# A change to a kernel

A Trainium2 kernel in Tile. Each change is traced through the code before it is run; then its result is given, and at the end why.

## The inputs

From the reference program:

~~~python
kernel_name = 'mk_macaron_d1_jaxref_r2_6da5e8'
~~~

The reference program's inputs, by name, type and shape:

~~~text
L0_attn_x: float32 [8, 1024, 512]
L0_attn_Wq: float32 [512, 512]
L0_attn_bq: float32 [512]
L0_attn_Wk: float32 [512, 512]
L0_attn_bk: float32 [512]
L0_attn_Wv: float32 [512, 512]
L0_attn_bv: float32 [512]
L0_attn_Wo: float32 [512, 512]
L0_attn_bo: float32 [512]
L0_ffn_w_router: float32 [512, 32]
L0_ffn_w_gate: float32 [32, 512, 512]
L0_ffn_w_up: float32 [32, 512, 512]
L0_ffn_w_down: float32 [32, 512, 512]
~~~

## The kernel

This version passes the check below. Parts that the changes do not touch are left out, as marked.

~~~python
import math
from contextlib import ExitStack
import numpy as np
import concourse.bass as bass
import concourse.tile as tile
from concourse import mybir
from concourse._compat import with_exitstack
from concourse.bass_types import dram_disjoint_views
from concourse.masks import make_identity, make_upper_triangular
F32 = mybir.dt.float32
I32 = mybir.dt.int32
BF16 = mybir.dt.bfloat16
AF = mybir.ActivationFunctionType
ALU = mybir.AluOpType
AX = mybir.AxisListType
PSUM = bass.MemoryType.PSUM
DRAM = bass.MemoryType.DRAM
P = 128
NHEAD = 16
HD = 32
EPS = 1e-5
CAPACITY_FACTOR = 1.25
G = 8
WAIT, PE, DVE = "wait", "pe", "dve"
def at_once(steps):
    while True:
        try:
            next(steps)
        except StopIteration as end:
            return end.value
class Block:
    def __init__(self, nc, tc, T, D, E, F):
        self.nc, self.tc = nc, tc
        self.T, self.D, self.E, self.F = T, D, E, F
        self.NT, self.KD, self.KF = T // P, D // P, F // P
        self.C = int(math.ceil(CAPACITY_FACTOR * T / E))
        self.NB = -(-self.C // P)
# ... lines 38 to 43 stand in the diff
        make_identity(nc, self.ident)
        self.before = pool.tile([P, P], F32, name="before")
        make_upper_triangular(nc, self.before, val=1.0, diag=False)
        self.ones = pool.tile([P, P], F32, name="ones")
        nc.vector.memset(self.ones, 1.0)
        self.rev = pool.tile([P, G, self.E], F32, name="rev")
        nc.gpsimd.iota(
            self.rev, pattern=[[0, G], [-1, self.E]], base=self.E, channel_multiplier=0,
            allow_small_or_imprecise_dtypes=True,
        )
        self.token = pool.tile([P, self.NT], F32, name="token")
# ... lines 55 to 58 left out
        self.w_router = pool.tile([P, self.KD, self.E], F32, name="w_router")
        nc.sync.dma_start(self.w_router, w_router.rearrange("(k p) e -> p k e", p=P))
        self.fold = pool.tile([P, self.E], F32, name="fold")
        nc.vector.tensor_copy(self.fold, self.ident[:, 0 : self.E])
        for k in range(1, P // self.E):
            nc.vector.tensor_tensor(
                self.fold, self.fold, self.ident[:, k * self.E : (k + 1) * self.E], ALU.add
# ... lines 66 to 68 left out
    def stats(self, pool, mv, x):
        st = pool.tile([P, 6], F32, tag="bnst", bufs=4, name="st")
        self.nc.vector.bn_stats(st, x)
        self.nc.vector.bn_aggr(mv, st)
    def normalizing(self, pool, mv):
        nc, G = self.nc, mv.shape[1]
        r, n, r2, n2 = (
            pool.tile([P, G], F32, tag=name, name=name) for name in ("rstd", "nmr", "r2", "n2")
        )
        nc.vector.tensor_scalar(r, mv[:, :, 1], EPS, None, ALU.add)
        nc.gpsimd.tensor_tensor(r, r, self.power[:, 0:G], ALU.pow)
        yield WAIT, 2
        nc.vector.scalar_tensor_tensor(n, mv[:, :, 0], -1.0, r, ALU.mult, ALU.mult)
        nc.vector.tensor_scalar(r2, r, 0.5, 1.0, ALU.mult, ALU.add)
        nc.vector.tensor_scalar(n2, n, 0.5, None, ALU.mult)
        return r, n, r2, n2
    def normalize(self, h, x, by, j):
        r, n, _, _ = by
# ... lines 87 to 92 stand in the diff
            out, x, r2[at, j : j + 1], n2[at, j : j + 1], ALU.mult, ALU.add
        )
    def transposed(self, psum, tag, out, x):
# ... lines 96 to 108 stand in the diff
        for k in range(KD):
            nc.tensor.matmul(
                pl[k * E : (k + 1) * E, :], self.w_router[:, k, :], xT[:, k, :],
# ... lines 112 to 118 stand in the diff
        for j in range(4):
# ... lines 120 to 126 stand in the diff
        rev = self.rev[:, 0:G, :]
        def wide(name):
            return pool.tile([P, G, E], F32, tag=name, bufs=1, name=name)
        def narrow(name, dtype=F32):
            return pool.tile([P, G], dtype, tag=name, bufs=2, name=name)
        def over_e(x):
            return x.unsqueeze(2).to_broadcast([P, G, E])
        token = self.token[:, t0 : t0 + G]
        ex, oh = wide("ex"), wide("oh")
        mx, se, m = narrow("mx"), narrow("se"), narrow("m")
        row = pool.tile([P, G, 2], F32, tag="row", name="row")
        yield DVE, 1.5
        nc.vector.tensor_reduce(mx, lg, AX.X, ALU.max)
        nc.vector.tensor_tensor(ex, lg, over_e(mx), ALU.subtract)
        nc.scalar.activation(ex, ex, AF.Exp)
        nc.vector.tensor_tensor(lg, lg, over_e(mx), ALU.is_equal)
        nc.vector.tensor_tensor(lg, lg, rev, ALU.mult)
        yield DVE, 1.6
        nc.vector.tensor_reduce(m, lg, AX.X, ALU.max)
        nc.vector.tensor_tensor(oh, rev, over_e(m), ALU.is_equal)
        run = pool.tile([P, G + 1, E], F32, tag="run", bufs=2, name="run")
        nc.vector.tensor_copy(run[:, 0, :], carry)
        for j in range(G):
            nc.vector.tensor_tensor(run[:, j + 1, :], run[:, j, :], oh[:, j, :], ALU.add)
        yield WAIT, 1
        yield PE, 1.2
        pp = psum.tile([P, G, E], F32, tag=tag, name="pp")
        nc.tensor.matmul(
            pp.rearrange("p g e -> p (g e)"), self.before,
            oh.rearrange("p g e -> p (g e)"), start=True, stop=False,
        )
        nc.tensor.matmul(
            pp.rearrange("p g e -> p (g e)"), self.ones,
            run[:, 0:G, :].rearrange("p g e -> p (g e)"), start=False, stop=True,
        )
        nc.vector.tensor_tensor(lg, pp, oh, ALU.mult)
        yield DVE, 1.2
        nc.vector.tensor_reduce(se, ex, AX.X, ALU.add)
        nc.vector.reciprocal(se, se)
        nc.vector.tensor_scalar(row[:, :, 1], se, 0.5, None, ALU.mult)
        nc.vector.tensor_copy(row[:, :, 0], token)
        pos, ok, s, u = narrow("pos"), narrow("ok"), narrow("s"), narrow("u")
        slot = narrow("slot", I32)
        nc.vector.tensor_reduce(pos, lg, AX.X, ALU.add)
        yield DVE, 2.0
        nc.vector.scalar_tensor_tensor(s, m, float(-P), pos, ALU.mult, ALU.add)
        for i in range(1, self.NB):
            nc.vector.tensor_scalar(
                u, pos, float(i * P), float((E - 1) * P), ALU.is_ge, ALU.mult
            )
            nc.vector.tensor_tensor(s, s, u, ALU.add)
        nc.vector.tensor_scalar(ok, pos, float(C), None, ALU.is_lt)
        nc.vector.tensor_scalar(s, s, float(E * P - self.NS), None, ALU.add)
        nc.vector.tensor_tensor(s, s, token, ALU.subtract)
# ... lines 181 to 191 left out
    def experts(self, table, src, dst, w_gate, w_up, w_down):
        nc, tc, C, KD, KF, D, E, T = self.nc, self.tc, self.C, self.KD, self.KF, self.D, self.E, self.T
        NB, n, half = self.NB, self.last, self.D // 2
        parts = [(i, min(P, C - i)) for i in range(0, C, P)]
        wide = dram_disjoint_views(dst, E * NB)
        with (
            tc.tile_pool(name="et", bufs=1) as tp,
            tc.tile_pool(name="ew", bufs=2) as wp,
            tc.tile_pool(name="ea", bufs=2) as ap,
            tc.tile_pool(name="eps", bufs=2, space=PSUM) as ps,
        ):
            R = NB * E
            rows = tp.tile([R, P, 2], F32, name="slots")
            nc.sync.dma_start(rows, table[0 : self.NS, :].rearrange("(r s) c -> r s c", s=P))
            nc.vector.tensor_copy(rows[R - E : R, n:P, :], rows[R - E : R, 0:n, :])
            at = [tp.tile([P, R], F32, name=f"at{i}") for i in range(2)]
            for i in range(2):
                pt = ps.tile([P, R], F32, tag="tp", name="pt")
# ... lines 210 to 220 left out
            for e in range(E):
# ... lines 222 to 227 left out
                mv = ap.tile([P, NB, 2], F32, tag="mv", name="mv")
# ... lines 229 to 236 left out
                by = at_once(self.normalizing(ap, mv))
# ... lines 238 to 242 left out
                rest = ap.tile([P, half], F32, tag="rest", name="rest")
# ... lines 244 to 249 left out
                for k in range(KD):
                    tp_ = ps.tile([P, C], F32, tag="tp", name="tp")
                    for i, (a, m) in enumerate(parts):
                        nc.tensor.transpose(
                            tp_[:, a : a + m], b[:m, i, k * P : (k + 1) * P],
                            self.ident[:m, :m],
# ... lines 256 to 258 left out
                for f in range(KF):
                    gp = ps.tile([P, C], F32, tag="gp", name="gp")
                    up = ps.tile([P, C], F32, tag="up", name="up")
                    for acc, w in ((gp, wg), (up, wu)):
                        for k in range(KD):
                            nc.tensor.matmul(
                                acc, w[:, k, f * P : (f + 1) * P], bT[:, k, :],
                                start=(k == 0), stop=(k == KD - 1),
# ... lines 267 to 269 left out
                    nc.vector.tensor_tensor(a[:, f, :], sg, up, ALU.mult)
                for i in range(NB):
                    yp = ps.tile([P, D], F32, tag="yp", name="yp")
                    ys = ap.tile([P, D], F32, tag="ys", bufs=3, name="ys")
                    gate = gates[:, i * E + e : i * E + e + 1]
                    index = go[:, i * E + e : i * E + e + 1]
                    to = wide[e * NB + i]
                    if i < NB - 1:
# ... lines 278 to 282 left out
                        nc.vector.scalar_tensor_tensor(
                            ys, yp, gate, x[:, i, :], ALU.mult, ALU.add
                        )
                    else:
                        for f in range(KF):
                            for c in range(2):
                                nc.tensor.matmul(
                                    yp[c * n : (c + 1) * n, 0:half], a[:, f, i * P : C],
                                    wd[:, f, c * half : (c + 1) * half],
                                    start=(f == 0), stop=(f == KF - 1),
                                )
                        ys = ys[:, 0:half]
                        nc.vector.scalar_tensor_tensor(
                            ys, yp[:, 0:half], gate, rest, ALU.mult, ALU.add
                        )
                        to = to.rearrange("t (c d) -> (t c) d", c=2)
                    nc.gpsimd.indirect_dma_start(
                        out=to, out_offset=bass.IndirectOffsetOnAxis(ap=index, axis=0),
                        in_=ys, in_offset=None, bounds_check=to.shape[0] - 1, oob_is_err=False,
                    )
class Attention:
    SLOTS = 16
    def __init__(self, s, L, B, x1, x2, out, table, inverse, zero, weights, biases, cos, sin):
        self.s, self.nc, self.tc = s, s.nc, s.tc
        self.L, self.B, self.LT, self.KD = L, B, L // P, s.KD
        self.x1, self.x2, self.out, self.table, self.carry = x1, x2, out, table, zero
# ... lines 309 to 320 stand in the diff
        self.advance(entry)
    def queue(self, entry):
        self.tasks.insert(sum(other[3] <= entry[3] for other in self.tasks), entry)
    def product(self):
        if entry := self.ready(PE):
            self.tasks.remove(entry)
            self.queue(entry)
            self.advance(entry)
    def advance(self, entry):
        try:
            kind, n = next(entry[0])
        except StopIteration:
            self.tasks.remove(entry)
            return
        entry[1:3] = (kind, self.now + n) if kind == WAIT else (kind, n)
    def ready(self, kind):
        for entry in self.tasks:
# ... lines 338 to 345 stand in the diff
                    self.advance(entry)
                elif entry[1] == DVE and self.credit >= entry[2]:
                    self.credit -= entry[2]
                    self.advance(entry)
                else:
                    break
    def finish(self):
        while self.tasks:
            self.now += 1
            self.step(100)
            while self.ready(PE):
                self.product()
    def group(self):
        try:
# ... lines 360 to 392 stand in the diff
        with (
            tc.tile_pool(name="bw", bufs=1) as wp,
            tc.tile_pool(name="b", bufs=2) as pool,
            tc.tile_pool(name="bps", bufs=1, space=PSUM) as psum,
        ):
# ... lines 398 to 403 stand in the diff
                self.load_qk(0, 0)
                for f in self.project(0, 0):
                    at_once(f())
                    self.now += 1
                    self.step(100)
                self.finish()
# ... lines 410 to 462 stand in the diff
        nc, s, KD, L = self.nc, self.s, self.KD, self.L
        D = s.D
        bq, bk, bv, bo = self.biases
        self.cs = wp.tile([P, L], F32, name="cs")
        self.sn = wp.tile([P, L], F32, name="sn")
        nc.sync.dma_start(self.cs, self.cos)
        nc.sync.dma_start(self.sn, self.sin)
        self.bias = wp.tile([P, 3, KD], F32, name="bias")
        for i, a in enumerate((bq, bk, bv)):
            nc.sync.dma_start(self.bias[:, i, :], a)
        self.scale = 1.0 / math.sqrt(HD)
        nc.vector.tensor_scalar(
            self.bias[:, 0, :], self.bias[:, 0, :], self.scale, None, ALU.mult
        )
        self.ident16 = wp.tile([P, P], BF16, name="ident16")
        nc.vector.tensor_copy(self.ident16, s.ident)
        self.ones16 = wp.tile([P, P], BF16, name="ones16")
        nc.vector.memset(self.ones16, 1.0)
# ... lines 481 to 489 stand in the diff
            nc.vector.tensor_copy(wide, self.bias[:, 2, k : k + 1].to_broadcast([P, P]))
            nc.tensor.matmul(
                pb, wide, self.w_vo[:, k, :], start=(k == 0), stop=(k == KD - 1)
            )
        nc.vector.tensor_tensor(bo_, bo_, pb, ALU.add)
        self.bo16 = wp.tile([P, D], BF16, name="bo16")
        nc.vector.memset(self.bo16, 0.0)
        piece = self.pool.tile([P, D], BF16, tag="piece", bufs=1, name="piece")
        for i in range(3):
            nc.vector.tensor_copy(piece, bo_)
# ... lines 500 to 515 stand in the diff
            x = pool.tile([P, D], F32, tag="xt", bufs=4, name="xt")
            nc.sync.dma_start(x, self.x1[t * P : (t + 1) * P, :])
            xs.append(x)
        yield WAIT, 1
        since = self.now
        mv = pool.tile([P, 4, 2], F32, tag="mv", name="mv")
        for j, x in enumerate(xs):
            yield DVE, 0.9
# ... lines 524 to 542 stand in the diff
        for which in range(2):
            self.nc.sync.dma_start(
                w[:, which, :, :],
                self.weights[which][:, c * P : (c + 1) * P].rearrange("(k p) e -> p k e", p=P),
            )
        self.w_qk[b, c] = w
    def project(self, b, c):
        nc, pool, KD = self.nc, self.pool, self.KD
        if b == self.B:
# ... lines 552 to 585 stand in the diff
            a, m, z = h * HD, h * HD + half, (h + 1) * HD
            nc.sync.dma_start(rot[a:m, :], raw[m:z, :])
            nc.sync.dma_start(rot[m:z, :], raw[a:m, :])
# ... lines 589 to 605 stand in the diff
                    if k == KD // 2:
                        yield
                    nc.tensor.matmul(
# ... lines 609 to 767 stand in the diff
                for c in range(KD):
# ... lines 769 to 781 stand in the diff
        yield DVE, 0.9
# ... lines 783 to 816 stand in the diff
    w_router, w_gate, w_up, w_down, cos, sin, out,
):
    nc = tc.nc
    B, L, D = x.shape
    E, _, F = w_gate.shape
    T = B * L
    s = Block(nc, tc, T, D, E, F)
    NT, NG = s.NT, s.NT // G
    dram = ctx.enter_context(tc.tile_pool(name="dram", bufs=1, space=DRAM))
    x1 = dram.tile([T, D], F32, name="x1")
    x2 = dram.tile([T, D], F32, name="x2")
    tables = [dram.tile([s.NS + T, 2], F32, name=f"table{i}") for i in range(2)]
    inverse = [dram.tile([P // HD, 512], F32, name=f"inverse{i}") for i in range(2)]
    const = ctx.enter_context(tc.tile_pool(name="const", bufs=1))
    s.constants(const, w_router)
    zero = const.tile([P, E], F32, name="zero")
    nc.vector.memset(zero, 0.0)
    xf = x.rearrange("b l d -> (b l) d")
    of = out.rearrange("b l d -> (b l) d")
    with (
        tc.tile_pool(name="a", bufs=3) as pool,
        tc.tile_pool(name="aps", bufs=6, space=PSUM) as psum,
    ):
        none = pool.tile([P, s.NS // P, 2], F32, tag="none", bufs=1, name="none")
        nc.vector.memset(none[:, :, 0], float(T))
        nc.vector.memset(none[:, :, 1], 0.0)
        for table in tables:
            nc.scalar.dma_start(
                table[0 : s.NS, :].rearrange("(p r) c -> p r c", p=P), none
            )
        views = dram_disjoint_views(tables[0], NT)
        carry = zero
        for g in range(NG):
            rows = slice(g * G * P, (g + 1) * G * P)
            xg = pool.tile([P, G, D], F32, tag="xg", name="xg")
            hg = pool.tile([P, G, D], F32, tag="hg", name="hg")
            mv = pool.tile([P, G, 2], F32, tag="mv", name="mv")
            nc.sync.dma_start(xg, xf[rows, :].rearrange("(j p) d -> p j d", p=P))
            for j in range(G):
                s.stats(pool, mv[:, j, :], xg[:, j, :])
            by = at_once(s.normalizing(pool, mv))
            for j in range(G):
                s.normalize(hg[:, j, :], xg[:, j, :], by, j)
                s.rest(xg[:, j, :], xg[:, j, :], by, j)
            nc.sync.dma_start(x1[rows, :].rearrange("(j p) d -> p j d", p=P), xg)
            lg = pool.tile([P, G, E], F32, tag="lg", name="lg")
            for j in range(0, G, 4):
                at_once(s.logits(
                    [hg[:, j + i, :] for i in range(4)], lg[:, j : j + 4, :], pool, psum, "ps"
                ))
            carry = at_once(s.route(g * G, lg, pool, psum, "ps", carry, views))
    s.experts(tables[0], xf, x1, w_gate, w_up, w_down)
    Attention(
        s, L, B, x1, x2, of, dram_disjoint_views(tables[1], NT), inverse, zero,
# ... lines 871 to 881 left out
def kernel(**inputs):
# ... lines 883 to 894 left out
    arrays, args = {}, {}
    for name, a in given.items():
        a = np.ascontiguousarray(a)
        arrays[f"in_{name}"] = a
        args[name] = nc.dram_tensor(
# ... lines 900 to 906 left out
~~~

## The check

Each version is built for the chip and then run in the instruction-level simulator with its race detector on. The run must end, and the outputs must be finite and agree with the reference within bounds. A version can fail by a data race, a semaphore race, a deadlock, NaN or inf, wrong values, a read of memory that it has not written, or a refusal by the build. The simulator fills memory that was never written with NaN and refuses most reads of bytes that still belong to an earlier tile. Tile gives a tile its slot at its first write; tiles of one tag take their slots in the order in which the code first writes them, while other ready work may be reordered; a deadlock over slots is found when the kernel is built. The race detector takes semaphore waits and drains, with what follows from them, as order. Queue order serves between TensorE's matmuls and transposes, except in the row-tile case below; on another engine it does not order a compute instruction's write after an earlier compute instruction's read, whatever the distance. It also counts as data races, when nothing orders them, two engines on one PSUM bank and 32-partition quadrant, reads included; two matmuls from different row tiles of one tiling mode into one bank and quadrant; and two Pool instructions in which different Q7 cores both read or both write the same 16 partitions, the cores being counted from each operand's start partition. A wait on an engine's compute instruction covers its earlier compute instructions. Most reads of SBUF or PSUM bytes last written under another tensor's name are refused, padding included.

## Change 1, to the kernel above

~~~diff
--- before.py
+++ after.py
@@ -38,6 +38,7 @@
         self.last = self.C - (self.NB - 1) * P
         assert E * self.NB <= P and self.last * 2 == P and D % 2 == 0
         self.NS = self.NB * E * P
+        self.copy = nc.scalar.copy
     def constants(self, pool, w_router):
         nc = self.nc
         self.ident = pool.tile([P, P], F32, name="ident")
@@ -87,6 +88,11 @@
         self.nc.scalar.activation(
             h, x, AF.Identity, bias=n[:, j : j + 1], scale=r[:, j : j + 1]
         )
+    def normalize_(self, h, x, by, j):
+        r, n, _, _ = by
+        self.nc.vector.tensor_scalar(
+            h, x, r[:, j : j + 1], n[:, j : j + 1], ALU.mult, ALU.add
+        )
     def rest(self, out, x, by, j, at=slice(0, P)):
         _, _, r2, n2 = by
         self.nc.vector.tensor_scalar(
@@ -96,13 +102,18 @@
         tp = psum.tile([P, self.KD, P], F32, tag=tag, name="tp")
         for k in range(self.KD):
             self.nc.tensor.transpose(tp[:, k, :], x[:, k * P : (k + 1) * P], self.ident)
-        self.nc.scalar.copy(out, tp)
+        self.copy(out, tp)
     def logits(self, hs, lg, pool, psum, tag, bufs=2):
         nc, E, KD = self.nc, self.E, self.KD
         xT = pool.tile([P, KD, 4 * P], F32, tag="xT", bufs=bufs, name="xT")
-        for j, h in enumerate(hs):
+        j = 0
+        for h in hs:
+            if isinstance(h, tuple):
+                yield h
+                continue
             yield PE, 0.6
             self.transposed(psum, tag, xT[:, :, j * P : (j + 1) * P], h)
+            j += 1
         yield WAIT, 1
         yield PE, 1.1
         pl = psum.tile([P, 4 * P], F32, tag=tag, name="pl")
@@ -112,7 +123,7 @@
                 start=True, stop=True,
             )
         parts = pool.tile([P, 4 * P], F32, tag="parts", bufs=1, name="parts")
-        nc.scalar.copy(parts, pl)
+        self.copy(parts, pl)
         yield WAIT, 1
         yield PE, 1.8
         lp = psum.tile([P, 4, E], F32, tag=tag, name="lp")
@@ -120,7 +131,7 @@
             nc.tensor.matmul(
                 lp[:, j, :], parts[:, j * P : (j + 1) * P], self.fold, start=True, stop=True
             )
-        nc.scalar.copy(lg, lp)
+        self.copy(lg, lp)
         yield WAIT, 1
     def route(self, t0, lg, pool, psum, tag, carry, table):
         nc, E, C, G = self.nc, self.E, self.C, lg.shape[1]
@@ -309,12 +320,12 @@
         self.inverse = inverse
         self.done = set()
         self.there = set()
-        self.using = False
+        self.routed = 0
         self.weights, self.biases, self.cos, self.sin = weights, biases, cos, sin
         self.tasks, self.behind, self.half, self.now = [], [], None, 0
         self.credit = 0.0
         self.hT, self.w_qk, self.qk, self.v, self.oT = ({} for _ in range(5))
-        self.mrow, self.xs, self.mv = ({} for _ in range(3))
+        self.mrow, self.over, self.mv, self.held = ({} for _ in range(4))
     def start(self, task, rank=2):
         entry = [task, None, 0, rank]
         self.queue(entry)
@@ -338,8 +349,8 @@
             if entry[1] == kind and (kind != WAIT or entry[2] <= self.now):
                 return entry
         return None
-    def step(self, share=1.8):
-        self.credit = min(self.credit + share, max(share, 2.7))
+    def step(self, share, most=2.4):
+        self.credit = min(self.credit + share, max(share, most))
         for entry in list(self.tasks):
             while entry in self.tasks:
                 if entry[1] == WAIT and entry[2] <= self.now:
@@ -360,33 +371,33 @@
             next(self.half)
         except StopIteration:
             self.half = None
-    def stage(self, tops, sums, fill, begin):
+    def stage(self, top, sum_, fill, begin, whole=False):
         for i in range(self.SLOTS):
             self.now += 1
-            if tops:
-                tops[i]()
+            prs = {}
+            self.phase(top, sum_, i, 0, prs)
             for rank, task in begin.get(i, ()):
                 self.start(task, rank)
-            self.step()
+            self.step(1.3 if top else 4)
             if self.half:
                 assert i not in fill
                 self.group()
             elif i in fill:
-                group, whole = fill[i]
-                self.half = group()
+                self.half = fill[i]()
                 self.group()
                 if whole:
                     self.group()
-            else:
+            self.phase(top, sum_, i, 2, prs)
+            self.last_sums()
+            if sum_:
+                self.behind.append((*sum_, i, prs))
+            if not self.half:
                 self.product()
-            behind, self.behind = self.behind, []
-            if sums:
-                sums[i]()
-            self.divides = False
-            for f in behind:
-                f()
-            if not self.half and not self.divides:
-                self.product()
+            self.step(0.9)
+    def last_sums(self):
+        for args in self.behind:
+            self.weighed(*args)
+        self.behind = []
     def run(self):
         nc, tc = self.nc, self.tc
         F, KD = mybir.EngineType, self.KD
@@ -398,6 +409,8 @@
             self.pool, self.psum = pool, psum
             self.constants(wp)
             with tc.manual_schedule(engines={F.PE, F.Activation, F.DVE, F.Pool}):
+                self.s.copy = nc.vector.tensor_copy
+                self.load(2)
                 for half in range(2):
                     self.start(self.prepare(0, half, 0))
                     self.finish()
@@ -410,53 +423,64 @@
                 units = [(b, c) for b in range(self.B) for c in range(KD)]
                 for i, (b, c) in enumerate(units):
                     self.stage(
-                        self.tops(b, c), self.sums(*units[i - 1]) if i else None,
-                        self.fill(b, c), self.begin(b, c),
+                        (b, c), units[i - 1] if i else None, self.fill(b, c), self.begin(b, c),
+                        whole=(i == 0),
                     )
                 b = self.B - 1
                 self.stage(
-                    None, self.sums(*units[-1]), {}, {1: [(2, self.finished(b - 1, 1))]}
+                    None, units[-1], dict(zip((9, 10, 11, 12), self.output(b, 0))),
+                    {14: [(2, self.finished(b, 0))]}, whole=True,
                 )
-                for f in self.behind:
-                    f()
+                self.last_sums()
+                for f in self.output(b, 1):
+                    at_once(f())
+                    self.now += 1
+                    self.step(100)
+                self.start(self.finished(b, 1))
                 self.finish()
-                self.load_o()
-                for half in range(2):
-                    for f in self.output(b, half):
-                        at_once(f())
-                    self.start(self.finished(b, half))
-                    self.finish()
+                self.s.copy = nc.scalar.copy
     def begin(self, b, c):
         tasks = {}
-        if c == 0:
-            tasks[2] = [(0, self.loaded(2))]
-            if b > 1:
-                tasks[1] = [(2, self.finished(b - 2, 1))]
         if c == 1:
-            tasks[6] = [(0, self.loaded(3))]
+            if b > 0:
+                tasks[2] = [(0, self.loaded(3))]
             if b + 1 < self.B:
-                tasks[0] = [(1, self.prepare(b + 1, 0, 3))]
+                tasks[3] = [(1, self.prepare(b + 1, 0, 3))]
         if c == 2:
             if b + 1 < self.B:
-                tasks[6] = [(1, self.prepare(b + 1, 1, 4))]
+                tasks[2] = [(1, self.prepare(b + 1, 1, 4))]
             if b > 0:
-                tasks[5] = [(1, self.finished(b - 1, 0))]
+                tasks[3] = [(2, self.finished(b - 1, 0))]
+        if c == 3:
+            if 0 < b < self.B - 1:
+                tasks[2] = [(0, self.loaded(2))]
+            if b > 0:
+                tasks[3] = [(2, self.finished(b - 1, 1))]
         return tasks
     def fill(self, b, c):
         qk = self.project(*self.following(b, c))
-        o = [self.output(b - 1, half) for half in range(2)] if b > 0 else [[], []]
+        if b == c == 0:
+            self.v_groups = self.values(0)
+            v, self.v_groups = self.v_groups[:7], self.v_groups[7:]
+            return dict(enumerate(qk + v))
         if c == 0:
-            self.v_groups = self.values(b)
-        v = self.v_groups
-        groups, begins, whole = (
-            (qk + v[:5], (1, 2, 4, 6, 8, 9, 11, 13, 15), (1, 8)),
-            (v[5:] + qk + o[0][:2], (1, 2, 4, 6, 8, 9, 11, 13, 15), (1, 8)),
-            (o[0][2:] + qk, (1, 3, 5, 7, 9, 11) if o[0] else (5, 7, 9, 11), ()),
-            (o[1][:2] + qk + o[1][2:], None, ()),
-        )[c]
+            v, self.v_groups = self.v_groups[:4], self.v_groups[4:]
+            return dict(zip((0, 2, 4, 6, 8, 10, 12, 14), qk + v))
+        first, others = [], []
+        if c == 1:
+            first = self.v_groups
+            self.o_groups = [f for half in range(2) for f in self.output(b - 1, half)] if b else []
+        elif self.o_groups:
+            first, self.o_groups = self.o_groups[:1], self.o_groups[1:]
         if c == 3:
-            begins = ((1, 3) if o[1] else ()) + ((5, 7, 9, 11) if qk else ()) + (13, 15)
-        return {i: (group, i in whole) for i, group in zip(begins, groups)}
+            if b + 1 < self.B:
+                self.v_groups = self.values(b + 1)
+                others, self.v_groups = self.v_groups[:3], self.v_groups[3:]
+        else:
+            others, self.o_groups = self.o_groups[:3], self.o_groups[3:]
+        return (
+            dict(zip((0,), first)) | dict(zip((2, 4, 8, 12), qk)) | dict(zip((6, 10, 14), others))
+        )
     def following(self, b, c):
         return (b, c + 1) if c + 1 < self.KD else (b + 1, 0)
     def constants(self, wp):
@@ -481,9 +505,10 @@
         self.pieces = [wp.tile([P, 4, 4, HD], BF16, name=f"pieces{i}") for i in range(2)]
         for t in self.pieces:
             nc.vector.memset(t, 0.0)
-        bo_ = self.pool.tile([P, D], F32, tag="o", bufs=1, name="bo")
+        self.junk = wp.tile([P, 512], F32, name="junk")
+        bo_ = self.pool.tile([P, D], F32, tag="oT", bufs=9, name="bo")
         nc.sync.dma_start(bo_, bo.partition_broadcast(P))
-        self.load_o()
+        self.load(3)
         pb = self.psum.tile([P, D], F32, tag="m", name="pb")
         for k in range(KD):
             wide = self.pool.tile([P, P], F32, tag="wide", name="wide")
@@ -500,16 +525,18 @@
             p = slice(i * 32, i * 32 + 1)
             nc.vector.tensor_copy(self.bo16[p, :], piece[p, :])
             nc.vector.tensor_tensor(bo_, bo_, piece, ALU.subtract)
-    def load(self, a):
+    def load(self, which):
         self.w_vo = self.pool.tile([P, self.KD, self.s.D], F32, tag="wvo", bufs=1, name="wvo")
-        self.nc.sync.dma_start(self.w_vo, a.rearrange("(k p) e -> p k e", p=P))
-    def load_o(self):
-        self.load(self.weights[3])
+        self.nc.sync.dma_start(
+            self.w_vo, self.weights[which].rearrange("(k p) e -> p k e", p=P)
+        )
     def loaded(self, which):
-        self.load(self.weights[which])
+        self.load(which)
         yield from ()
     def prepare(self, b, half, later):
         nc, s, pool, D = self.nc, self.s, self.pool, self.s.D
+        while half and (b, 0) not in self.there:
+            yield WAIT, 1
         xs = []
         for j in range(4):
             t = b * self.LT + half * 4 + j
@@ -524,19 +551,13 @@
             s.stats(pool, mv[:, j, :], x)
         yield DVE, 0.2
         by = yield from s.normalizing(pool, mv)
-        def row(j):
-            h = pool.tile([P, D], F32, tag="h", name="h")
-            s.normalize(h, xs[j], by, j)
-            return h
-        yield WAIT, 1
-        h = row(0)
         yield WAIT, max(1, later + since - self.now)
         self.hT[b, half] = hT = pool.tile([P, self.KD, 4 * P], F32, tag="hT", bufs=3, name="hT")
-        for j in range(4):
-            ahead = row(j + 1) if j < 3 else None
+        for j, x in enumerate(xs):
+            yield DVE, 0.5
+            s.normalize_(x, x, by, j)
             yield PE, 0.6
-            s.transposed(self.psum, "m", hT[:, :, j * P : (j + 1) * P], h)
-            h = ahead
+            s.transposed(self.psum, "m", hT[:, :, j * P : (j + 1) * P], x)
         self.there.add((b, half))
     def load_qk(self, b, c):
         w = self.pool.tile([P, 2, self.KD, P], F32, tag="wqk", name="wqk")
@@ -552,34 +573,33 @@
             return []
         self.load_qk(*self.following(b, c))
         w = self.w_qk[b, c]
-        self.qk[b, c] = dst = []
+        self.qk[b, c] = dst = {}
         work = []
-        for n in range(2):
-            for which in range(2):
-                def group(n=n, which=which):
-                    assert (b, n) in self.there, (b, n, self.now)
-                    if n == 0:
-                        name = "qk"[which]
-                        dst.append(pool.tile([P, self.L], F32, tag=name, bufs=3, name=name))
-                    acc = self.psum.tile([P, 512], F32, tag="m", name="pq")
-                    for k in range(KD):
-                        if k == KD // 2:
-                            yield
-                        nc.tensor.matmul(
-                            acc, w[:, which, k, :], self.hT[b, n][:, k, :],
-                            start=(k == 0), stop=(k == KD - 1),
-                        )
-                    self.start(self.rotated(dst[which], which, c, n, acc), rank=0)
-                work.append(group)
+        for which, n in ((0, 0), (1, 0), (1, 1), (0, 1)):
+            def group(n=n, which=which):
+                assert (b, n) in self.there, (b, c, n)
+                if n == 0:
+                    name = "qk"[which]
+                    dst[which] = pool.tile([P, self.L], F32, tag=name, bufs=3, name=name)
+                acc = self.psum.tile([P, 512], F32, tag="m", name="pq")
+                for k in range(KD):
+                    if k == KD // 2:
+                        yield
+                    nc.tensor.matmul(
+                        acc, w[:, which, k, :], self.hT[b, n][:, k, :],
+                        start=(k == 0), stop=(k == KD - 1),
+                    )
+                self.start(self.rotated(dst[which], b, c, which, n, acc), rank=0)
+            work.append(group)
         return work
-    def rotated(self, dst, which, c, n, acc):
+    def rotated(self, dst, b, c, which, n, acc):
         nc, pool = self.nc, self.pool
         cols = slice(n * 512, (n + 1) * 512)
         raw = pool.tile([P, 512], F32, tag="raw", name="raw")
         rot = pool.tile([P, 512], F32, tag="rot", name="rot")
-        nc.scalar.activation(
-            raw, acc, AF.Identity, bias=self.bias[:, which, c : c + 1],
-            scale=self.scale if which == 0 else 1.0,
+        nc.vector.tensor_scalar(
+            raw, acc, self.scale if which == 0 else 1.0, self.bias[:, which, c : c + 1],
+            ALU.mult, ALU.add,
         )
         half = HD // 2
         for h in range(P // HD):
@@ -589,17 +609,17 @@
         yield WAIT, 1
         nc.gpsimd.tensor_tensor(raw, raw, self.cs[:, cols], ALU.mult)
         yield WAIT, 1
-        yield DVE, 1.4
+        yield DVE, 1.3
         nc.vector.tensor_tensor(rot, rot, self.sn[:, cols], ALU.mult)
         nc.vector.tensor_tensor(dst[:, cols], raw, rot, ALU.add)
-        self.done.add((c, which, n))
+        self.done.add((b, c, which, n))
     def values(self, b):
         nc, KD, D, LT = self.nc, self.KD, self.s.D, self.LT
         self.v[b] = {}
         work = []
         for t in range(LT):
             def group(t=t):
-                self.v[b][t] = v = self.pool.tile([P, D], F32, tag="v", bufs=12, name="v")
+                v = self.pool.tile([P, D], F32, tag="v", bufs=12, name="v")
                 acc = self.psum.tile([P, D], F32, tag="m", name="pv")
                 hT, at = self.hT[b, t // 4], t % 4 * P
                 for k in range(KD):
@@ -609,159 +629,129 @@
                         acc, hT[:, k, at : at + P], self.w_vo[:, k, :],
                         start=(k == 0), stop=(k == KD - 1),
                     )
-                nc.scalar.copy(v, acc)
+                nc.vector.tensor_copy(v, acc)
+                self.v[b][t] = v
             work.append(group)
         return work
-    def scores(self, left, right, before=None):
-        nc = self.nc
-        scs = []
-        for pair in (0, 2):
-            sc = self.psum.tile([P, 2, 512], F32, tag="s", bufs=3, name="sc")
-            if before:
-                for i in range(2):
-                    before(sc[:, i, :], pair + i)
-            for i in range(2):
-                at = slice((pair + i) * HD, (pair + i + 1) * HD)
+    def phase(self, top, sum_, i, pair, prs):
+        nc, pool, psum = self.nc, self.pool, self.psum
+        other = 2 - pair
+        heads = [slice(h * HD, (h + 1) * HD) for h in range(4)]
+        if sum_:
+            q, k = self.qk[sum_][0], self.qk[sum_][1]
+            n, t = divmod(i, self.LT)
+            row = self.mrow[(*sum_, n)]
+            sb = psum.tile([P, 2, 512], F32, tag="sb", name="sb")
+            for h in range(2):
+                at = (other + h) * HD
                 nc.tensor.matmul(
-                    sc[:, i, :], left[at, :], right[at, :], start=not before, stop=True
+                    sb[:, h, :], self.ones16[at : at + 3, :], row[at : at + 3, :],
+                    start=True, stop=False,
                 )
-            scs.append((pair, sc))
-        return scs
-    def tops(self, b, c):
-        nc = self.nc
-        q, k = self.qk[b, c]
-        assert self.done == {(c, i, n) for i in range(2) for n in range(2)}, (b, c, self.done, self.tasks)
-        self.done.clear()
-        self.mrow[b, c] = {}
-        bursts = []
-        for g in range(2):
-            held = {}
-            for j in range(4):
-                for n in range(2):
-                    def burst(g=g, j=j, n=n, held=held):
-                        if j == n == 0:
-                            held["nm"] = self.pool.tile([P, 2, 4, 4], F32, tag="nm", name="nm")
-                        t = g * 4 + j
-                        scs = self.scores(
-                            q[:, t * P : (t + 1) * P], k[:, n * 512 : (n + 1) * 512]
-                        )
-                        for pair, sc in scs:
-                            nc.vector.tensor_reduce(
-                                held["nm"][:, n, j, pair : pair + 2], sc, AX.X, ALU.max,
-                                negate=True,
-                            )
-                        if j == 3 and n == 1:
-                            self.start(self.rows_of(b, c, g, held["nm"]), rank=0)
-                    bursts.append(burst)
-        return bursts
-    def rows_of(self, b, c, g, nm):
+        if top:
+            qa, ka = self.qk[top][0], self.qk[top][1]
+            g, rest = divmod(i, 8)
+            m, j = divmod(rest, 4)
+            assert {(*top, 0, g), (*top, 1, m)} <= self.done, (top, i, self.done, self.tasks)
+            if rest == pair == 0:
+                self.held = {
+                    name: pool.tile([P, 2, 4, 4], F32, tag=name, name=name)
+                    for name in ("nm", "se")
+                }
+            nm, se = (self.held[name] for name in ("nm", "se"))
+            sa = psum.tile([P, 2, 512], F32, tag="sa", bufs=2, name="sa")
+            for h in range(2):
+                at = heads[pair + h]
+                nc.tensor.matmul(
+                    sa[:, h, :], qa[at, (g * 4 + j) * P : (g * 4 + j + 1) * P],
+                    ka[at, m * 512 : (m + 1) * 512], start=True, stop=True,
+                )
+        if sum_:
+            for h in range(2):
+                at = heads[other + h]
+                nc.tensor.matmul(
+                    sb[:, h, :], k[at, t * P : (t + 1) * P], q[at, n * 512 : (n + 1) * 512],
+                    start=False, stop=True,
+                )
+            prs[other] = pr = pool.tile([P, 2, 512], F32, tag="pr", bufs=4, name="pr")
+            nc.scalar.activation(pr, sb, AF.Exp)
+        if top:
+            nc.vector.tensor_reduce(
+                nm[:, m, j, pair : pair + 2], sa, AX.X, ALU.max, negate=True
+            )
+            for h in range(pair, pair + 2):
+                nc.scalar.activation(
+                    self.junk, sa[:, h - pair, :], AF.Exp, bias=nm[:, m, j, h : h + 1],
+                    accum_out=se[:, m, j, h : h + 1],
+                )
+            if rest == 7 and pair == 2:
+                self.start(self.rows_of(*top, g, nm, se), rank=0)
+    def rows_of(self, b, c, g, nm, se):
         nc, pool = self.nc, self.pool
-        yield DVE, 1.2
+        yield WAIT, 1
+        yield DVE, 0.4
         m = pool.tile([P, 4, 4], F32, tag="top", name="top")
+        away = pool.tile([P, 2, 4, 4], F32, tag="away", name="away")
+        nc.vector.tensor_tensor(m, nm[:, 0, :, :], nm[:, 1, :, :], ALU.min)
+        for n in range(2):
+            nc.vector.tensor_tensor(away[:, n, :, :], m, nm[:, n, :, :], ALU.subtract)
+        nc.scalar.activation(away, away, AF.Exp)
+        yield WAIT, 1
+        yield DVE, 1.6
+        nc.vector.tensor_tensor(se, se, away, ALU.mult)
+        over = pool.tile([P, 4, 4], F32, tag="sum", name="sum")
+        nc.vector.tensor_tensor(over, se[:, 0, :, :], se[:, 1, :, :], ALU.add)
+        nc.vector.reciprocal(over, over)
         p = self.pieces[g]
-        nc.vector.tensor_tensor(m, nm[:, 0, :, :], nm[:, 1, :, :], ALU.min)
         for i in range(3):
             nc.vector.tensor_copy(p[:, :, :, i], m)
             if i < 2:
                 nc.vector.tensor_tensor(m, m, p[:, :, :, i], ALU.subtract)
         yield WAIT, 1
-        yield PE, 0.6
-        tp = self.psum.tile([P, 4, P], BF16, tag="m", name="tp16")
+        yield PE, 0.7
+        bank = self.psum.tile([P, 512], F32, tag="m", name="tp16")
+        tp = bank[:, 0:256].bitcast(BF16).rearrange("p (t q) -> p t q", t=4)
         for t in range(4):
             nc.tensor.transpose(
                 tp[:, t, :], p[:, t, :, :].rearrange("p h d -> p (h d)"), self.ident16
             )
-        self.mrow[b, c][g] = row = pool.tile([P, 512], BF16, tag="mrow", bufs=4, name="mrow")
-        nc.scalar.copy(row, tp.rearrange("p t q -> p (t q)"))
-    def sums(self, b, c):
-        nc, pool, LT = self.nc, self.pool, self.LT
-        q, k = self.qk[b, c]
-        bursts = []
-        self.oT[b, c] = {}
-        for n in range(2):
-            held = {}
-            for t in range(LT):
-                def burst(t=t, n=n, held=held):
-                    row = self.mrow[b, c][n]
-                    def shift(sc, h):
-                        at = h * HD
-                        nc.tensor.matmul(
-                            sc, self.ones16[at : at + 3, :], row[at : at + 3, :],
-                            start=True, stop=False,
-                        )
-                    scs = self.scores(
-                        k[:, t * P : (t + 1) * P], q[:, n * 512 : (n + 1) * 512], shift
-                    )
-                    prs = []
-                    for pair, sc in scs:
-                        pr = pool.tile([P, 2, 512], F32, tag="pr", bufs=6, name="pr")
-                        nc.scalar.activation(pr, sc, AF.Exp)
-                        prs.append(pr)
-                    self.behind.append(lambda: self.weighed(b, c, n, t, prs, held))
-                bursts.append(burst)
-        return bursts
-    def weighed(self, b, c, n, t, prs, held):
+        nc.tensor.transpose(
+            bank[0:16, 256:384], over.rearrange("p t h -> p (t h)"), self.s.ident
+        )
+        self.mrow[b, c, g] = row = pool.tile([P, 512], BF16, tag="mrow", bufs=4, name="mrow")
+        nc.vector.tensor_copy(row, tp.rearrange("p t q -> p (t q)"))
+        few = pool.tile([16, P], F32, tag="few", name="few")
+        nc.vector.tensor_copy(few, bank[0:16, 256:384])
+        kept = self.inverse[g]
+        nc.sync.dma_start(kept.rearrange("h (t q) -> t h q", q=P), few)
+        self.over[b, c, g] = d = pool.tile([P, 512], F32, tag="d", bufs=3, name="d")
+        for h in range(4):
+            nc.sync.dma_start(
+                d[h * HD : (h + 1) * HD, :], kept[h : h + 1, :].partition_broadcast(HD)
+            )
+    def weighed(self, b, c, i, prs):
         nc, LT = self.nc, self.LT
+        n, t = divmod(i, LT)
         if t == 0:
-            held["po"] = self.psum.tile([P, 512], F32, tag="po", name="po")
+            self.po = self.psum.tile([P, 512], F32, tag="po", name="po")
         for h in range(4):
             at = h * HD
             nc.tensor.matmul(
-                held["po"][at : at + HD, :], self.v[b][t][:, c * P + at : c * P + at + HD],
-                prs[h // 2][:, h % 2, :], start=(t == 0), stop=(t == LT - 1),
-            )
-        if t == 0:
-            held["acc"] = prs
-        elif t < LT - 1:
-            (a, b_), (p, q) = held["acc"], prs
-            nc.vector.tensor_tensor(a, a, p, ALU.add)
-            nc.vector.tensor_tensor(b_[:, 0, :], b_[:, 0, :], q[:, 0, :], ALU.add)
-            nc.gpsimd.tensor_tensor(b_[:, 1, :], b_[:, 1, :], q[:, 1, :], ALU.add)
-        else:
-            self.divides = True
-            self.start(self.divided(b, c, n, [held["acc"], prs], held["po"]))
-    def divided(self, b, c, n, parts, po):
-        nc, pool = self.nc, self.pool
-        den = self.psum.tile([P, 512], F32, tag="m", name="pd")
-        for i, prs in enumerate(parts):
-            for h in range(4):
-                at = h * HD
-                nc.tensor.matmul(
-                    den[at : at + HD, :], self.s.ones[:, 0:HD], prs[h // 2][:, h % 2, :],
-                    start=(i == 0), stop=(i == len(parts) - 1),
-                )
-        o = pool.tile([P, 512], F32, tag="o", bufs=1, name="o")
-        nc.scalar.copy(o, po)
-        d = pool.tile([P, 512], F32, tag="d", bufs=1, name="d")
-        nc.scalar.copy(d, den)
-        few = pool.tile([P, 16], F32, tag="few", bufs=1, name="few")
-        for h in range(4):
-            at = h * HD
-            nc.sync.dma_start(few[at : at + HD, :], d[at : at + 1, :])
-        yield WAIT, 2
-        yield DVE, 0.3
-        nc.vector.reciprocal(few, few)
-        nc.sync.dma_start(self.inverse[n].rearrange("h (p f) -> (h p) f", f=16), few)
-        for h in range(4):
-            at = h * HD
-            nc.sync.dma_start(
-                d[at : at + HD, :], self.inverse[n][h : h + 1, :].partition_broadcast(HD)
-            )
-        yield WAIT, 2
-        self.oT[b, c][n] = oT = pool.tile([P, 512], F32, tag="oT", bufs=9, name="oT")
-        nc.gpsimd.tensor_tensor(oT, o, d, ALU.mult)
+                self.po[at : at + HD, :], self.v[b][t][:, c * P + at : c * P + at + HD],
+                prs[h // 2 * 2][:, h % 2, :], start=(t == 0), stop=(t == LT - 1),
+            )
+        if t == LT - 1:
+            self.oT[b, c, n] = oT = self.pool.tile([P, 512], F32, tag="oT", bufs=9, name="oT")
+            nc.vector.tensor_tensor(oT, self.po, self.over[b, c, n], ALU.mult)
     def output(self, b, half):
         nc, pool, KD, D = self.nc, self.pool, self.KD, self.s.D
         work = []
         for j in range(4):
             def group(j=j):
                 if j == 0:
-                    assert not self.using
-                    self.using = True
                     self.mv[b, half] = pool.tile([P, 4, 2], F32, tag="mv3", name="mv3")
-                    self.xs[b, half] = []
                 t = b * self.LT + half * 4 + j
-                x = pool.tile([P, D], F32, tag="xr", bufs=4, name="xr")
+                x = pool.tile([P, D], F32, tag="xr", name="xr")
                 nc.sync.dma_start(x, self.x1[t * P : (t + 1) * P, :])
                 acc = self.psum.tile([P, D], F32, tag="m", name="px")
                 nc.tensor.matmul(acc, self.ones16, self.bo16, start=True, stop=False)
@@ -769,13 +759,12 @@
                     if c == KD // 2:
                         yield
                     nc.tensor.matmul(
-                        acc, self.oT[b, c][half][:, j * P : (j + 1) * P], self.w_vo[:, c, :],
+                        acc, self.oT[b, c, half][:, j * P : (j + 1) * P], self.w_vo[:, c, :],
                         start=False, stop=(c == KD - 1),
                     )
                 nc.vector.tensor_tensor(x, x, acc, ALU.add)
                 nc.sync.dma_start(self.x2[t * P : (t + 1) * P, :], x)
                 self.start(self.measured(self.mv[b, half][:, j, :], x), rank=1)
-                self.xs[b, half].append(x)
             work.append(group)
         return work
     def measured(self, mv, x):
@@ -783,34 +772,35 @@
         self.s.stats(self.pool, mv, x)
     def finished(self, b, half):
         nc, s, pool, D = self.nc, self.s, self.pool, self.s.D
-        xs = self.xs[b, half]
+        while self.routed < b * 2 + half:
+            yield WAIT, 1
         yield DVE, 0.2
         by = yield from s.normalizing(pool, self.mv[b, half])
-        t0 = b * self.LT + half * 4
-        def row(j):
-            h = pool.tile([P, D], F32, tag="h3", name="h3")
-            s.normalize(h, xs[j], by, j)
-            self.start(left(j))
-            return h
+        first = b * self.LT + half * 4
+        def fetch(j):
+            x = pool.tile([P, D], F32, tag="h3", bufs=3, name="h3")
+            nc.sync.dma_start(x, self.x2[(first + j) * P : (first + j + 1) * P, :])
+            return x
+        xs = [fetch(0)]
+        yield WAIT, 2
+        def rows():
+            for j in range(4):
+                if j < 3:
+                    xs.append(fetch(j + 1))
+                yield from left(j)
+                yield xs[j]
         def left(j):
-            yield WAIT, 1
-            yield DVE, 0.4
-            s.rest(xs[j], xs[j], by, j)
-            t = t0 + j
-            nc.sync.dma_start(self.out[t * P : (t + 1) * P, :], xs[j])
-            self.using = j < 3
-        def rows():
-            h = row(0)
-            for j in range(4):
-                ahead = row(j + 1) if j < 3 else None
-                yield h
-                h = ahead
-        yield WAIT, 1
-        lg = pool.tile([P, 4, s.E], F32, tag="lg", bufs=1, name="lg")
+            yield DVE, 1.0
+            rest = pool.tile([P, D], F32, tag="rs", name="rs")
+            s.rest(rest, xs[j], by, j)
+            nc.sync.dma_start(self.out[(first + j) * P : (first + j + 1) * P, :], rest)
+            s.normalize_(xs[j], xs[j], by, j)
+        lg = pool.tile([P, 4, s.E], F32, tag="lg", name="lg")
         yield from s.logits(rows(), lg, pool, self.psum, "m", bufs=1)
         self.carry = yield from s.route(
-            t0, lg, pool, self.psum, "m", self.carry, self.table
-        )
+            first, lg, pool, self.psum, "m", self.carry, self.table
+        )
+        self.routed += 1
 @with_exitstack
 def tile_macaron(
     ctx: ExitStack, tc: tile.TileContext, x, wqT, wkT, wvT, woT, bq, bk, bv, bo,
~~~

### Trace

1. Hunks in order.
- `self.copy`; `normalize_` on VectorE; `transposed` and `logits` use `self.copy`; `logits` passes tuples through.
- Attention: `routed`, `over`, `held`; `step(share, most)`.
- `stage` calls `phase` twice a slot, then `last_sums`, and steps 1.3 and 0.9.
- `run`, `begin`, `fill`: new order of groups, `load(which)` on tag `wvo`.
- `constants`: `junk`, `bo` on tag `oT`.
- `prepare`: normalizes `xt` in place.
- `project`: dict `dst`, order q0, k0, k1, q1; `rotated` on VectorE.
- `phase`: PSUM `sb` and `sa`, tiles `nm`, `se`, `pr`. `rows_of`: `away`, `sum`, `few`, `d`.
- `weighed` multiplies by `d`; `finished` fetches `x2` again.

2. PSUM banks. `m` 1, `sb` [P,2,512] 2, `sa` 2 slots of 2 = 4, `po` 1: 8 banks, exactly the memory. `pd` and `s` are gone, and `tp16` is one bank with bf16 in columns 0:256 and the fp32 transpose in 256:384.

3. Row tiles. Does one bank meet two row tiles unordered? `sb[:, h, :]` takes `ones16[at : at + 3]` and then `k[at]` with the same `at`, one row tile. The next phase uses another tile in the same bank, but the slot (bufs=1) is free only after `activation(pr, sb, AF.Exp)`, a wait that covers the earlier matmuls. `sa` has one head per bank. Closed.

4. Two engines on `sa`. VectorE reduces both banks into `nm`; ScalarE's Exp takes `bias=nm[...]`, so it follows the reduce. The next matmul waits on the readers. The Trainium skill's collision rule is met.

5. Start flags. Each `sb` bank: ones with `start=True`, scores with `start=False`, no other group in that bank. In `rows_of` the bf16 transposes clear bits only and the fp32 transpose overwrites its own columns; nothing accumulates there. The skill page on PSUM says clearing leaves data.

6. Arithmetic. `nm` = -max per key half; `m` = min = -max overall; `away = m - nm` is at most 0; `se * exp(away)`, summed over halves, gives the denominator for exp(s + m). `over[p, t, h]` transposed is row t*4+h; `kept` viewed `t h q` takes that order and `d` rows h*32..+31 hold head h. `oT = po * d` fits. [4,4,128] against [16,128] has 2048 elements on each side; the replaced code copied [1,512] into [32,16], so the two shapes need not be the same.

7. Operands. `tensor_scalar(raw, acc, 1.0, bias[P,1])` mixes an immediate and a pointer, PSUM in, SBUF out. `tensor_copy(row, tp...)` reads bf16 PSUM, legal. `weighed` has one PSUM input. GpSimd touches SBUF only.

8. Slots of `pr` (4). Slot i writes two while the two of i-1 live; `last_sums` in slot i reads those. Slot i+1 finds two free.

9. `v` (12). Stage (b,3) makes 3, (b+1,0) makes 4, (b+1,1) 1. The 13th is copied in slot 11 of (b+1,0); `v[b][0]` was last read for i=8 in slot 9. The 14th goes in slot 13 against slot 10. Closed.

10. `oT` (9). `oT[b,0,0]` at slot 8 of (b,1) is the ninth. `oT[b,0,1]` comes in `last_sums` of slot 0 in (b,2). Is one free? Half 0's last group starts in that slot before `last_sums` and has read c=0 and c=1 when it yields, so `oT[b-1,0,0]` is released. Tight, and closed by the order in `stage`.

11. `hT` (3). `hT[b+1,1]` needs `hT[b,0]`, whose last readers are q0 and k0 in slots 2 to 5 of (b,2). `prepare` begins at slot 2, and its stats (3.6 credit), a WAIT 2 and another WAIT bring the first transpose to slot 7 or later.

12. `w_vo`. Values end in slot 1 of (b,1) and `loaded(3)` starts at slot 2. Outputs: 3 in c=1, 1+3 in c=2, 1 in slot 0 of c=3 = 8; `loaded(2)` at slot 2. The last b keeps weights 3 for the tail. b=0 keeps weights 2 from `self.load(2)`. Right weights everywhere.

13. Asserts in `phase`. Slot 0 needs q0,k0; slot 4 k1; slot 8 q1. Fill slots 2, 4, 8, 12 of the stage before finish by 13, and `rotated` takes about two more. In (0,0) the whole groups run in slots 0..3, and raw's third writer at slot 2 follows the first `rotated`, whose DVE step comes in slot 2's `step` before the group.

14. `d` (3) and `mrow` (4): d(u,0) is read in slot 8 of u+1, d(u,1) in slot 0 of u+2, d(u+1,0) is made near slot 11. At most three live.

15. Tag `se` is shared between `held` and `narrow("se")`, 2 slots. Could it deadlock? Both held tiles live from slot 8's first phase until `rows_of`'s DVE 1.6 step in slot 9, and again from slot 0 to 1. Route's `se` is written and read inside one step after the `pp` product; products fall on odd slots when all even ones are filled. The likeliest danger is `pp` at slot 7 or 15 with short credit. A hand run of finished(b-1,0): t0 in slot 1 of (b,3), pl 13, lp 15, `pp` in slot 5 of the next stage with credit 2.0 against 1.2, so `se` lands in slot 5. The following route lands near slot 9, after `rows_of`'s step. No collision was found, though later trips were not all counted.

16. `se` and `nm` are filled for all m, j, h before `rows_of` (started at rest 7, pair 2). `measured` for the last group runs in slot 1 or 2, before `finished` at slot 3 reads `mv3`. `few`, `d` and `rest` are fully written. `x2` is a tracked DRAM tile stored before the fetch. `xr` (2) holds: measured drains between groups.

17. SBUF: `pr` falls by 8 KiB, `h`, two `xr` and `o` go, against `d` +4 KiB, `rs` +4, `h3` +2, `junk` +2; no growth.

18. Weighing: nothing certain was found. The riskiest access is the shared `se` slot, then `oT`'s tenth tile, which the order of `self.group()` before `last_sums` closes. A pass is expected; a slot deadlock is the main rival.

Verdict before the run: it passes the check (chance of passing: 70 in 100).

### Result

The version deadlocked.

~~~text
DeadlockException: Deadlock detected!
Tile wvo_14633 (needed by I-14634, InstDMACopy from kernel.py::530) is waiting for a slot of tag 'wvo' (without tag= or offset=, a tile's tag is its name) of pool 'b' (bufs=1); all of that tag's slots are held by wvo_13047.
Tile wqk_14517 (needed by I-14518, InstDMACopy from kernel.py::565) is waiting for a slot of tag 'wqk' (without tag= or offset=, a tile's tag is its name) of pool 'b' (bufs=2); all of that tag's slots are held by wqk_12934, wqk_13692.
Tile h3_14883 (needed by I-14884, InstDMACopy from kernel.py::782) is waiting for a slot of tag 'h3' (without tag= or offset=, a tile's tag is its name) of pool 'b' (bufs=3); all of that tag's slots are held by h3_14388, h3_14481, h3_14801.
Tile xt_16155 (needed by I-16156, InstDMACopy from kernel.py::544) is waiting for a slot of tag 'xt' (without tag= or offset=, a tile's tag is its name) of pool 'b' (bufs=4); all of that tag's slots are held by xt_13807, xt_13809, xt_13811, xt_13813.
Tile xr_14542 (needed by I-14543, InstDMACopy from kernel.py::755) is waiting for a slot of tag 'xr' (without tag= or offset=, a tile's tag is its name) of pool 'b' (bufs=2); all of that tag's slots are held by xr_14232, xr_14441.
Tile se_14020 (needed by I-14148, InstTensorReduce from kernel.py::175) is waiting for a slot of tag 'se' (without tag= or offset=, a tile's tag is its name) of pool 'b' (bufs=2); all of that tag's slots are held by se_13699, se_14106.
Tile tp_14202 (needed by I-14203, InstMatmult from kernel.py::104) is waiting for a slot of tag 'm' of pool 'bps' (bufs=1); all of that tag's slots are held by pq_14126.
If the tiles on a line above must be live at the same time, raise bufs= for their tag or give some of them another tag.
  line 893, in kernel: with tile.TileContext(nc) as tc:
~~~

## Trying a fix

Step 15 named this rival: `se_14020`, from `narrow("se")`, waits in route's reduction of `ex` while `self.held` tiles `se_13699` and `se_14106` fill both slots. Their release waits for `rows_of`'s later VectorE multiply and the add after it. `held` needs its own tags; the other lines queue behind.

~~~diff
--- before.py
+++ after.py
@@ -656,5 +656,5 @@
             if rest == pair == 0:
                 self.held = {
-                    name: pool.tile([P, 2, 4, 4], F32, tag=name, name=name)
+                    name: pool.tile([P, 2, 4, 4], F32, tag=f"held_{name}", name=name)
                     for name in ("nm", "se")
                 }
~~~

With tags of their own, two `held` tiles have two slots, and a third is first written only after the first one's `rows_of`. Route's `se` then meets only earlier routes, which `self.routed` keeps apart. The cost is a few hundred bytes per partition. The main risk is a hidden second fault: `xr` with two slots depends on `measured` draining in time, and the numerical result was not reached before. Chance of passing: 68 in 100.

The patched version passed the check.

The pass confirms the shared tag `se` as the cause: separate tags let VectorE's order complete, and no second fault showed. The patch cures the fault, adds no order and gives up only a little SBUF. The estimate of a few hundred bytes per partition was too high: the two `held` slots keep their 128 bytes each, `nm` only changes its tag, and the addition is route's own two slots of `se`, 16 bytes each before padding. `nm` had no second user in the printed lines, so its rename to `held_nm` was not needed. That `xr` drains in time held in this build; the patched version was not run on a chip.

## Why change 1 failed

The deciding rules are from the message and the check: one tag shares its slots, and a tile takes one at its first write. The route's reduction then needs a third slot, and the multiply and the add after it, which would free one, stand behind it in VectorE's manual order. Before the change the `held` of `tops` had only `nm`, and in the printed lines of pool `b` only `route` used tag `se`.

On a chip. The build stops while the instructions are being ordered, so no program exists and nothing reaches a chip.

The trace in hindsight. Step 15 asked the right question and closed it wrongly. It rested on "No collision was found, though later trips were not all counted", and on a second route landing "near slot 9, after `rows_of`'s step", which was an estimate and not a count. A one-slot error decides the case, because both held tiles are live from slot 8's first phase until slot 9 at the earliest. Step 15 also took the `DVE, 1.6` step to fall in slot 9 without counting the credit that it needs.

The ids suggest that the blocked route is not the one counted by hand but one of the kind that step 15 put near slot 9, that of `finished(b - 2, 1)`, in stage (b,2): `xt_13807` fits `prepare(b + 1, 1, 4)` at slot 2 there, and `wvo_14633` fits `loaded(2)` in the next stage. This is likely; the message does not name the stage.

The printed code would have raised the alarm without an exact schedule. Nothing ties `route` to `rows_of`; credit, the `now` counter, the ranks of the tasks and the turns of `product` merely happen to separate them. Step 18 named this rival but still forecast a pass. The patched version removes the dependence on that count.

To carry over. When a hand-ordered kernel gives a new long-lived tile a tag that another task already uses, add up the tiles of both users that can be live together. If the total exceeds `bufs` and only a credit count keeps them apart, run every trip by hand, or treat a slot deadlock as possible and separate the tags.
